# A change to a kernel

A Trainium2 kernel in raw Bass. Each change is traced through the code before it is run; then its result is given, and at the end why.

## The inputs

The reference program's inputs, by name, type and shape:

~~~text
x: float32 [32, 64, 256]
ctx_1024: float32 [32, 64, 128]
fside_BxSx2_0: float32 [32, 64, 2]
L0_xattn_Wq: float32 [256, 256]
L0_xattn_Wkv: float32 [128, 512]
L0_xattn_Wout: float32 [256, 256]
L0_xattn_bout: float32 [256]
L0_ffn_gamma: float32 [256]
L0_ffn_beta: float32 [256]
L0_ffn_mu: float32 [256, 16, 128]
L0_ffn_scale: float32 [1]
L0_ffn_W1: float32 [16, 256, 64]
L0_ffn_b1: float32 [16, 64]
L0_ffn_W2: float32 [16, 64, 256]
L0_ffn_b2: float32 [16, 256]
~~~

## The kernel

This version passes the check below. Parts that the changes do not touch are left out, as marked.

~~~python
import concourse.bass as bass
from concourse import mybir
from contextlib import ExitStack
F32 = mybir.dt.float32
F32R = mybir.dt.float32r
ALU = mybir.AluOpType
ACT = mybir.ActivationFunctionType
AX = mybir.AxisListType
P = 128
BATCH, SEQ, DIM, CDIM = 32, 64, 256, 128
TILES = BATCH * SEQ // P
KD = DIM // P
HEADS, HD = 32, 8
EXPERTS, SLOTS, HID = 16, 128, 64
ES = EXPERTS * SLOTS
AHEAD = 4
BANK = 512
LN_EPS = 1e-5
L2_EPS = 1e-12
ROPE_FREQ = (1.0, 0.01)
SAFE = 80.0
GROUPS = 4
HC = HID + 1
VC = HD + 1
VBUF = 3
NQ = 4
LATE = 5
def wait(eng, sem, value):
    if isinstance(value, int) and value <= 0:
        return
    eng.wait_ge(sem, value)
def build(nc, x, ctx_in, pos, Wq, Wkv, Wout, bout, gamma, beta, mu, scale, W1, b1, W2, b2, out):
    ctx = ExitStack()
    with ctx:
        def sb(name, *shape, dt=F32):
            return ctx.enter_context(nc.sbuf_tensor(name, list(shape), dt))
        def split(name, *shape):
            return sb(name + "_h", *shape, dt=F32R), sb(name + "_l", *shape, dt=F32R)
        def sem(name):
            return ctx.enter_context(nc.semaphore(name))
        ident = sb("ident", P, P)
# ... lines 42 to 52 left out
        boutb = sb("boutb", P, DIM)
        scaleb = sb("scaleb", P, 1)
# ... lines 55 to 65 left out
        xa = sb("xa", P, TILES, DIM)
        ctile = sb("ctile", P, 8, CDIM)
        st1 = sb("st1", P, TILES, 6)
        ln1 = sb("ln1", P, 8, TILES)
        xl = sb("xl", P, 2, DIM)
        xn = sb("xn", P, 2, DIM)
        xT = split("xT", P, 2, 3, P)
        ra = sb("ra", P, 64, 8)
        rb = sb("rb", P, 64, 8)
        qkr = sb("qkr", P, 2, DIM)
        qT = sb("qT", P, 2, P)
        kT = sb("kT", P, 2, 4, P)
        vw = sb("vw", P, VBUF, 2, HEADS // 2, 2 * VC)
# ... lines 79 to 82 left out
        on = sb("on", P, DIM)
# ... lines 84 to 95 left out
        gT = split("gT", P, EXPERTS // 2, P)
        esT = sb("esT", 96, P, dt=F32R)
        bank = [ctx.enter_context(nc.psum_tensor(f"bank{i}", [P, BANK], F32)) for i in range(8)]
        x_loaded = [sem("x_loaded0"), sem("x_loaded1")]
        wqkv_loaded = sem("wqkv_loaded")
        small_loaded = sem("small_loaded")
        wo_loaded = sem("wo_loaded")
        pos_loaded = sem("pos_loaded")
        mu_loaded = sem("mu_loaded")
        w12_loaded = sem("w12_loaded")
        wb_loaded = sem("wb_loaded")
        ctx_loaded = [sem("ctx_loaded0"), sem("ctx_loaded1"), sem("ctx_loaded2")]
        bout_loaded = sem("bout_loaded")
        ident_step = sem("ident_step")
        consts_pool = sem("consts_pool")
        consts_dve = sem("consts_dve")
        ang_step = sem("ang_step")
        ang_ready = sem("ang_ready")
        sin_ready = sem("sin_ready")
# ... lines 115 to 117 left out
        muss_clamped = sem("muss_clamped")
# ... lines 119 to 121 left out
        rb_ready = sem("rb_ready")
# ... lines 123 to 130 left out
        st1_ready = sem("st1_ready")
        var1_step = sem("var1_step")
        var1_ready = sem("var1_ready")
        r1_step = sem("r1_step")
        r1_ready = sem("r1_ready")
        xn_ready = sem("xn_ready")
# ... lines 137 to 142 left out
        ropeab_done = sem("ropeab_done")
        qk_roped = sem("qk_roped")
        v_ready = sem("v_ready")
        q_filled = sem("q_filled")
        k_filled = sem("k_filled")
        q_ready = sem("q_ready")
        k0_ready = sem("k0_ready")
        k1_ready = sem("k1_ready")
        hmask_step = sem("hmask_step")
# ... lines 152 to 157 left out
        pT_ready = sem("pT_ready")
# ... lines 159 to 207 left out
        x_d = x.rearrange("b s d -> (b s) d").rearrange("(t p) d -> p t d", p=P)
# ... lines 209 to 211 left out
        def row(v, n):
            return v.rearrange("(a d) -> a d", a=1).broadcast_to([P, n])
        PER = BANK // (2 * HC)
        HG = [range(i, min(i + PER, EXPERTS)) for i in range(0, EXPERTS, PER)]
        GG = [(HG[i][0], HG[min(i + 1, len(HG) - 1)][-1] + 1) for i in range(0, len(HG), 2)]
        LB0 = (0, 1, 2, 5)
        HB = (4, 5, 0, 1, 2, 3)
        GB = (6, 4)
        NT = 16
        def flat(t):
            return (t if isinstance(t, bass.AP) else t[:]).rearrange("p a b -> p (a b)")
        wqkv_raw = flat(pT)[:, 0:(KD + 2) * DIM].rearrange("p (k n) -> p k n", n=DIM)
# ... lines 224 to 232 left out
        XW = EXPERTS * 2 * HC
# ... lines 234 to 239 left out
        def _(sp):
            def load_ctx(i, t0, t1):
                wait(sp, xT_filled, t1 - 8)
                sp.dma_start(ctile[:, t0 % 8:t0 % 8 + t1 - t0, :], ctx_d[:, t0:t1, :]).then_inc(ctx_loaded[i], 16)
            def turn_blocks(t):
                sp.wait_ge(eblk_ready, t * 4 + 4)
                wait(sp, g_filled, t * 2)
                for a in range(4):
                    for m in range(4):
                        sp.dma_start(eT[32 * m:32 * m + 32, a], eblk[32 * a:32 * a + 32, m]).then_inc(eT_loaded, 16)
            def store(t, p):
                sp.wait_ge(yo_ready, t + 1)
                sp.dma_start(out_d[:, t, :], yo[:, p, :]).then_inc(stored[p], 16)
            sp.dma_start(xa[:, 0:AHEAD, :], x_d[:, 0:AHEAD, :]).then_inc(x_loaded[0], 16)
            load_ctx(0, 0, 8)
            sp.dma_start(posb[:], pos_d).then_inc(pos_loaded, 16)
            sp.dma_start(wqkv_raw[:, 0:KD, :], Wq.rearrange("(k p) n -> p k n", p=P)).then_inc(wqkv_loaded, 16)
            sp.dma_start(wqkv_raw[:, KD:KD + 2, :], Wkv.rearrange("p (k n) -> p k n", k=2)).then_inc(wqkv_loaded, 16)
            sp.dma_start(xa[:, AHEAD:TILES, :], x_d[:, AHEAD:TILES, :]).then_inc(x_loaded[1], 16)
            sp.dma_start(scaleb[:], row(scale, 1)).then_inc(small_loaded, 16)
            sp.dma_start(boutb[:], row(bout, DIM)).then_inc(bout_loaded, 16)
            for k in range(KD):
                sp.dma_start(w1_raw[:, k * 1024:(k + 1) * 1024].rearrange("p (e h) -> p e h", h=HID),
                             W1[:, k * P:(k + 1) * P, :].rearrange("e p h -> p e h")).then_inc(w12_loaded, 16)
            sp.dma_start(w2_raw.rearrange("p (k d) -> p k d", d=DIM),
                         W2.rearrange("e h d -> (e h) d").rearrange("(k p) d -> p k d", p=P)).then_inc(w12_loaded, 16)
            sp.dma_start(wo[:], Wout.rearrange("(k p) n -> p k n", p=P)).then_inc(wo_loaded, 16)
            sp.dma_start(mu_raw[:], mu.rearrange("(k p) e s -> p k (e s)", p=P)).then_inc(mu_loaded, 16)
            load_ctx(1, 8, 12)
            load_ctx(2, 12, 16)
            sp.wait_ge(mu_ready, NQ * KD)
            sp.dma_start(b1b.rearrange("p e h -> p (e h)"), row(b1.rearrange("e h -> (e h)"), EXPERTS * HID))\
                .then_inc(wb_loaded, 16)
            sp.wait_ge(b2_cleared, 2)
            for r in (0, 32, 64):
                sp.dma_start(b2s[r:r + EXPERTS, :], b2).then_inc(wb_loaded, 16)
            sp.dma_start(gammab, row(gamma, DIM)).then_inc(wb_loaded, 16)
            sp.dma_start(betab, row(beta, DIM)).then_inc(wb_loaded, 16)
            for t in range(TILES):
                turn_blocks(t)
                if t:
                    store(t - 1, (t - 1) % 2)
            store(TILES - 1, 1)
            for p in range(2):
                sp.wait_ge(stored[p], 16 * TILES // 2)
        @block.gpsimd
        def _(pool):
# ... lines 287 to 293 left out
            g.memset(threehalf[:], 1.5).then_inc(consts_pool, 1)
            g.memset(b2s[:], 0.0).then_inc(b2_cleared, 1)
            g.memset(es3[:], 0.0).then_inc(b2_cleared, 1)
            pool.wait_ge(consts_pool, 4)
            def rsqrt(a, r, tmp, step, base):
                n = r.shape[1]
                g.tensor_tensor(tmp[0], a, mhalf[:, 0:n], ALU.pow).then_inc(step, 1)
                g.tensor_tensor(tmp[2], a, mhalf[:, 0:n], ALU.mult).then_inc(step, 1)
                pool.wait_ge(step, base + 1)
                g.tensor_tensor(tmp[1], tmp[0], tmp[0], ALU.mult).then_inc(step, 1)
                pool.wait_ge(step, base + 3)
                g.tensor_tensor(tmp[1], tmp[1], tmp[2], ALU.mult).then_inc(step, 1)
                pool.wait_ge(step, base + 4)
                g.tensor_tensor(tmp[1], tmp[1], threehalf[:, 0:n], ALU.add).then_inc(step, 1)
                pool.wait_ge(step, base + 5)
                return g.tensor_tensor(r, tmp[0], tmp[1], ALU.mult)
            def norm_x(t):
                wait(pool, xT_filled, t - 1)
                g.tensor_scalar(xn[:, t % 2, :], xa[:, t, :], ln1[:, 4, t].unsqueeze(1), ln1[:, 6, t].unsqueeze(1),
                                ALU.subtract, ALU.mult).then_inc(xn_ready, 1)
            def add_bout(t):
                g.tensor_tensor(xa[:, t, :], xa[:, t, :], boutb[:], ALU.add).then_inc(xb_ready, 1)
            def rope_sums(t):
                pool.wait_ge(ropeab_done, t * 2 + 2)
                wait(pool, q_filled, t)
                for e in range(2):
                    g.tensor_tensor(qkr[:].rearrange("p a (n e) -> p (a n) e", e=2)[:, :, e],
                                    ra[:].rearrange("p h (c e) -> p (h c) e", e=2)[:, :, e],
                                    rb[:].rearrange("p h (c e) -> p (h c) e", e=2)[:, :, 1 - e],
                                    ALU.add).then_inc(qk_roped, 1)
            def deviations(L, t0, t1, step, base, done):
                rsqrt(L[:, 5, t0:t1], L[:, 6, t0:t1], (L[:, 1, t0:t1], L[:, 3, t0:t1], L[:, 7, t0:t1]), step, base)\
                    .then_inc(done, 1)
            def split_pool(raw, halves, base, done):
                high, low = halves
                g.tensor_copy(high, raw).then_inc(split_step, 1)
                pool.wait_ge(split_step, base + 1)
                g.tensor_tensor(low, raw, high.bitcast(F32), ALU.subtract).then_inc(done, 1)
            def split_w(j):
                raw, halves, c = (w1_raw, w1, j) if j < NQ else (w2_raw, w2, j - NQ)
                if j == 0:
                    pool.wait_ge(w12_loaded, 48)
                cols = slice(c * BANK, (c + 1) * BANK)
                split_pool(raw[:, cols], [flat(h)[:, cols] for h in halves], j, w12_ready)
            def square_mu(c):
                if c == 0:
                    pool.wait_ge(mu_loaded, 16)
                cols = slice(c * BANK, (c + 1) * BANK)
                for k in range(KD):
                    g.tensor_tensor(musq[k][:, cols], mu_raw[:, k, cols], mu_raw[:, k, cols], ALU.mult)\
                        .then_inc(musq_ready, 1)
                pool.wait_ge(musq_ready, c * 3 + 2)
                g.tensor_tensor(musq[0][:, cols], musq[0][:, cols], musq[1][:, cols], ALU.add).then_inc(musq_ready, 1)
            def mu_norms():
                pool.wait_ge(muss_clamped, NQ)
                R = [mu_r[:, i, :] for i in range(5)]
# ... lines 350 to 364 left out
            def step(s, *work):
                if s + 1 < TILES:
                    rope_sums(s + 1)
                if s + 3 < TILES:
                    norm_x(s + 3)
                    add_bout(s + 3)
                for what, at in work:
                    what(*at)
            pool.wait_ge(var1_ready, 1)
            deviations(ln1, 0, AHEAD, r1_step, 0, r1_ready)
            pool.wait_ge(r1_ready, 1)
            norm_x(0)
            norm_x(1)
            rope_sums(0)
            norm_x(2)
            pool.wait_ge(bout_loaded, 16)
            for t in range(3):
                add_bout(t)
            step(0, (split_w, (0,)), (split_w, (1,)))
            pool.wait_ge(var1_ready, 2)
            deviations(ln1, AHEAD, TILES, r1_step, 5, r1_ready)
            pool.wait_ge(r1_ready, 2)
            step(1, (split_w, (2,)), (split_w, (3,)), (square_mu, (0,)))
            step(2, (square_mu, (1,)), (split_w, (4,)))
            step(3, (square_mu, (2,)), (split_w, (5,)))
            step(4, (square_mu, (3,)), (split_w, (6,)))
            step(5, (split_w, (7,)), (clear_xw, ()))
            step(6)
            step(7, (mu_norms, ()))
            for c in range(NQ):
                step(8 + c, (scale_mu, (c, 0)), (scale_mu, (c, 1)))
            step(12)
            step(13)
            pool.wait_ge(var_ready, 1)
            deviations(ln2, 0, TILES - LATE, r2_step, 0, r2_ready)
# ... lines 400 to 442 left out
        @block.scalar
        def _(act):
            a = nc.scalar
            act.wait_ge(wqkv_loaded, 32)
            a.copy(flat(wqkv[0]), flat(wqkv_raw)).then_inc(wqkv_step, 1)
            act.wait_ge(ang_ready, 1)
            a.activation(ang[:], ang[:], ACT.Sin).then_inc(sin_ready, 1)
            def exp_group(t, gr):
                act.wait_ge(sub_done, t * 4 + gr + 1)
                g = pb[:, t % 2, gr].rearrange("p h k -> p (h k)")
                a.activation(g, g, ACT.Exp, scale=HD ** -0.5).then_inc(p_ready, 1)
            def pT_copy(t, gr):
                act.wait_ge(pT_filled, t * 4 + gr + 1)
                if gr == 0:
                    wait(act, o_filled, t)
                a.copy(pT[:, 4 * gr:4 * gr + 4, :].rearrange("p a b -> p (a b)"), bank[6 + gr % 2][:])\
                    .then_inc(pT_ready, 1)
            def v_copy(t):
                act.wait_ge(v_filled, t + 1)
                wait(act, o_filled, t - VBUF + 1)
                for b in range(2):
                    for j in range(2):
                        src = bank[6][64 * b:64 * b + 64, 0:DIM].rearrange(
                            "p (n j d) -> p n j d", j=2, d=HD)[:, :, j, :]
                        a.copy(vw[64 * j:64 * j + 64, t % VBUF, b, :, j * VC:j * VC + HD], src).then_inc(v_ready, 1)
            def q_copy(t):
                act.wait_ge(q_filled, t + 1)
                wait(act, s_filled, t * 4)
                a.copy(qT[:], bank[6][:, DIM:2 * DIM].rearrange("p (j n) -> p j n", j=2)).then_inc(q_ready, 1)
            def k1_copy(t):
                for j in range(4):
                    a.activation(kT[:, 1, j, :], bank[5][:, 3 * P:4 * P], ACT.Copy, scale=hmask[:, j:j + 1])\
                        .then_inc(k1_ready, 1)
            def oT_copy(t, b=5):
                act.wait_ge(onT_filled, t + 1)
                a.copy(oT[:], bank[b][:, 0:DIM]).then_inc(oT_ready, 1)
            def xT_high(t):
                act.wait_ge(xT_filled, t + 1)
                a.copy(flat(xT[0][:, t % 2]), bank[7][:, 0:3 * P]).then_inc(xT_split, 1)
# ... lines 482 to 484 left out
            def step(s, norms=None):
                if s >= 1:
                    pT_copy(s - 1, 3)
                if norms is not None:
                    rb_copy(norms)
                exp_group(s, 0)
                if s + 2 < TILES:
                    xT_high(s + 2)
                if s + 1 < TILES:
                    v_copy(s + 1)
                else:
                    act.wait_ge(w12_ready, 2 * NQ)
                    sumsq(0, 0)
                    xlT_high(0)
                exp_group(s, 1)
                if s + 1 < TILES:
                    q_copy(s + 1)
                    k1_copy(s + 1)
                pT_copy(s, 0)
                exp_group(s, 2)
                if s >= 1:
                    oT_copy(s - 1)
                pT_copy(s, 1)
                exp_group(s, 3)
                pT_copy(s, 2)
            def sumsq(t, p):
                act.wait_ge(xl_ready, t + 1)
                a.activation(sq, xl[:, p, :], ACT.Square, accum_out=ss[:, p:p + 1]).then_inc(ss_ready, 1)
            def slot_exps(t, p, chunks=range(4), banks=HB):
                if 0 in chunks:
                    act.wait_ge(rn_ready, t + 1)
                    wait(act, es_ready, t)
                for c in chunks:
                    act.wait_ge(l_filled, t * 4 + c + 1)
                    a.activation(eb[:, 4 * c:4 * c + 4, :].rearrange("p a b -> p (a b)"), bank[banks[c]][:], ACT.Exp,
                                 scale=rn[:, p:p + 1], bias=nshift[:]).then_inc(e_ready, 1)
# ... lines 521 to 527 left out
            def gT_high(t):
                act.wait_ge(esT_filled, t + 1)
                a.copy(esT[:], bank[7][0:96, 0:P]).then_inc(esT_split, 1)
                for c in range(2):
                    act.wait_ge(g_filled, t * 2 + c + 1)
                    a.copy(gT[0][:, 4 * c:4 * c + 4, :].rearrange("p a b -> p (a b)"), bank[GB[c]][:])\
                        .then_inc(gT_split, 1)
# ... lines 535 to 540 left out
                gT_high(s)
                if sums:
                    sumsq(s + 2, p)
            act.wait_ge(consts_dve, 3)
            xT_high(0)
            v_copy(0)
            xT_high(1)
            q_copy(0)
            act.wait_ge(hmask_step, 2)
            k1_copy(0)
            a.activation(warm[:], hmask[:, 0:1], ACT.Exp).then_inc(warmed, 1)
            for s in range(TILES):
                step(s, s - 8 if 8 <= s < 8 + NQ else None)
            act.wait_ge(shift_ready, 1)
            slot_exps(0, 0, (0, 1), LB0)
            pT_copy(TILES - 1, 3)
# ... lines 557 to 564 left out
        @block.vector
        def _(dve):
            v = nc.vector
            v.memset(vw[:].rearrange("p a b c d -> p (a b c d)"), 0.0).then_inc(consts_dve, 1)
            dve.wait_ge(consts_dve, 1)
            for j in range(2):
                v.memset(vw[64 * j:64 * j + 64].rearrange("p a b c d -> p (a b c) d")[:, :, j * VC + HD], 1.0)\
                    .then_inc(consts_dve, 1)
            def moments(st, L, t0, t1, var_scale, var_bias, step, base, done):
                L = [L[:, i, t0:t1] for i in range(8)]
                st = [st[:, t0:t1, i] for i in range(6)]
                v.tensor_tensor(L[0], st[1], st[4], ALU.add).then_inc(step, 1)
                v.tensor_tensor(L[1], st[1], st[4], ALU.subtract).then_inc(step, 1)
                v.tensor_tensor(L[2], st[2], st[5], ALU.add).then_inc(step, 1)
                dve.wait_ge(step, base + 3)
                v.tensor_scalar(L[4], L[0], 0.5, None, ALU.mult).then_inc(step, 1)
                v.tensor_tensor(L[3], L[1], L[1], ALU.mult).then_inc(step, 1)
                dve.wait_ge(step, base + 5)
                v.tensor_scalar(L[3], L[3], DIM / 4.0, None, ALU.mult).then_inc(step, 1)
                dve.wait_ge(step, base + 6)
                v.tensor_tensor(L[2], L[2], L[3], ALU.add).then_inc(step, 1)
                dve.wait_ge(step, base + 7)
                v.tensor_scalar(L[5], L[2], var_scale / DIM, var_bias, ALU.mult, ALU.add).then_inc(done, 1)
            dve.wait_ge(x_loaded[0], 16)
            for t in range(AHEAD):
                v.bn_stats(st1[:, t, :], xa[:, t, :]).then_inc(st1_ready, 1)
            dve.wait_ge(st1_ready, AHEAD)
            moments(st1, ln1, 0, AHEAD, 1.0, LN_EPS, var1_step, 0, var1_ready)
            PI = 3.141592653589793
            PI32 = 3.1415925
            TURN_HI, ROUND = 6.28125, 12582912.0
            TURN_LO = 2 * PI - TURN_HI
# ... lines 597 to 614 left out
            def xT_low(t):
                dve.wait_ge(xT_split, t + 1)
                v.tensor_tensor(flat(xT[1][:, t % 2]), bank[7][:, 0:3 * P], flat(xT[0][:, t % 2]).bitcast(F32), ALU.subtract)\
                    .then_inc(xT_ready, 1)
            def rope_products(t):
                dve.wait_ge(qk_filled, t + 1)
                src = bank[4][:].rearrange("p (h c) -> p h c", c=8)
                v.tensor_tensor(ra[:], src, cosb[:, t, :].unsqueeze(1).broadcast_to([P, 64, 8]), ALU.mult)\
                    .then_inc(ropeab_done, 1)
                v.tensor_tensor(rb[:], src, sinb[:, t, :].unsqueeze(1).broadcast_to([P, 64, 8]), ALU.mult)\
                    .then_inc(ropeab_done, 1)
            def k_copy(t):
                dve.wait_ge(k_filled, t + 1)
                v.tensor_tensor(kT[:, 0], bank[4][:, 3 * P:4 * P].unsqueeze(1).broadcast_to([P, 4, P]),
                                hmask[:].unsqueeze(2).broadcast_to([P, 4, P]), ALU.mult).then_inc(k0_ready, 1)
            def softmax_max(t, gr):
                dve.wait_ge(s_filled, t * 4 + gr + 1)
                v.reduce_max(mx[:, gr, :], bank[gr][:].rearrange("p (h k) -> p h k", k=SEQ), AX.X)\
                    .then_inc(max_done, 1)
            def softmax_sub(t, gr):
                dve.wait_ge(max_done, t * 4 + gr + 1)
                v.tensor_tensor(pb[:, t % 2, gr], bank[gr][:].rearrange("p (h k) -> p h k", k=SEQ),
                                mx[:, gr, :].unsqueeze(2).broadcast_to([P, 8, SEQ]), ALU.subtract)\
                    .then_inc(sub_done, 1)
            def normalise(t):
                dve.wait_ge(o_filled, t + 1)
                o = bank[4][:, 0:HEADS * VC].rearrange("p (h c) -> p h c", c=VC)
                v.reciprocal(rc[:], o[:, :, HD]).then_inc(rc_done, 1)
                dve.wait_ge(rc_done, t + 1)
                v.tensor_tensor(on[:].rearrange("p (h d) -> p h d", d=HD), o[:, :, 0:HD],
                                rc[:].unsqueeze(2).broadcast_to([P, HEADS, HD]), ALU.mult).then_inc(on_ready, 1)
            def residual(t, b=5):
                dve.wait_ge(a_filled, t + 1)
                dve.wait_ge(xb_ready, t + 1)
                v.tensor_tensor(xa[:, t, :], bank[b][:, 0:DIM], xa[:, t, :], ALU.add).then_inc(x1_ready, 1)
            def stats(t):
                dve.wait_ge(x1_ready, t + 1)
                v.bn_stats(st2[:, t, :], xa[:, t, :]).then_inc(st2_ready, 1)
            def mu_clamp(q):
                dve.wait_ge(muss_ready, q + 1)
                v.tensor_scalar(mu_r[:, 0, 4 * q:4 * q + 4], bank[7][:, 3 * P:3 * P + 4], L2_EPS * L2_EPS, None, ALU.max)\
                    .then_inc(muss_clamped, 1)
            def step(s, norms=None):
                if s + 1 < TILES:
                    rope_products(s + 1)
                softmax_max(s, 0)
                softmax_sub(s, 0)
                if s + 1 == TILES:
                    xlT_copy(0)
                    clamp(0, 0)
                softmax_max(s, 1)
                if s >= 2:
                    residual(s - 2)
                softmax_sub(s, 1)
                if s + 2 < TILES:
                    xT_low(s + 2)
                if norms is not None:
                    mu_clamp(norms)
                softmax_max(s, 2)
                softmax_sub(s, 2)
                if s >= 1:
                    normalise(s - 1)
                if s + 1 < TILES:
                    k_copy(s + 1)
                softmax_max(s, 3)
                softmax_sub(s, 3)
                if s >= 2:
                    stats(s - 2)
# ... lines 683 to 691 left out
            def xlT_copy(t):
                dve.wait_ge(xlT_split, t + 1)
                v.tensor_tensor(flat(xlT[1]), bank[6][:, 0:DIM], flat(xlT[0]).bitcast(F32), ALU.subtract)\
                    .then_inc(xlT_ready, 1)
            dve.wait_ge(wqkv_step, 1)
            v.tensor_tensor(flat(wqkv[1]), flat(wqkv_raw), flat(wqkv[0]).bitcast(F32), ALU.subtract)\
                .then_inc(wqkv_ready, 1)
            xT_low(0)
            dve.wait_ge(sin_ready, 1)
            for e in range(2):
# ... lines 702 to 705 left out
                v.tensor_scalar(dst.rearrange("p t c f -> p (t c) f"), ang[:, 1].rearrange("p t c f -> p (t c) f"),
                                1.0 - 2.0 * e, None, ALU.mult).then_inc(rope_ready, 1)
            dve.wait_ge(x_loaded[1], 16)
            for t in range(AHEAD, AHEAD + 6):
                v.bn_stats(st1[:, t, :], xa[:, t, :]).then_inc(st1_ready, 1)
            dve.wait_ge(rope_ready, 4)
            rope_products(0)
            xT_low(1)
            dve.wait_ge(consts_pool, 4)
            v.reduce_sum(hmask_g[:], ident[:].rearrange("p (n d) -> p n d", d=HD), AX.X).then_inc(hmask_step, 1)
            dve.wait_ge(hmask_step, 1)
            v.reduce_sum(hmask[:], hmask_g[:].rearrange("p (g j) -> p j g", j=4), AX.X).then_inc(hmask_step, 1)
            for t in range(AHEAD + 6, TILES):
                v.bn_stats(st1[:, t, :], xa[:, t, :]).then_inc(st1_ready, 1)
                if t == AHEAD + 8:
                    dve.wait_ge(hmask_step, 2)
                    k_copy(0)
            for s in range(TILES - 1):
                if s == 1:
                    dve.wait_ge(st1_ready, TILES)
                    moments(st1, ln1, AHEAD, TILES, 1.0, LN_EPS, var1_step, 7, var1_ready)
                if s == 2:
                    dve.wait_ge(small_loaded, 16)
                    v.tensor_scalar(nshift[:], scaleb[:], -1.0, None, ALU.mult).then_inc(shift_step, 1)
                    dve.wait_ge(shift_step, 1)
                    v.tensor_tensor(nshift[:], nshift[:], scaleb[:], ALU.min).then_inc(shift_step, 1)
                    dve.wait_ge(shift_step, 2)
                    v.tensor_scalar(nshift[:], nshift[:], SAFE, 0.0, ALU.add, ALU.min).then_inc(shift_ready, 1)
                step(s, s - 3 if 3 <= s < 3 + NQ else None)
                if s == TILES - 4:
                    dve.wait_ge(st2_ready, TILES - LATE)
                    moments(st2, ln2, 0, TILES - LATE, 1 + LN_EPS, LN_EPS * LN_EPS, var_step, 0, var_ready)
# ... lines 738 to 836 left out
        def _(pe):
# ... lines 838 to 842 left out
                return mm(o, a[0], b[0], start=False, stop=last)
            def transpose_x(t):
                pe.wait_ge(xn_ready, t + 1)
                pe.wait_ge(ctx_loaded[0 if t < 8 else t // 4 - 1], 16)
                if t == 1:
                    pe.wait_ge(xT_ready, 1)
                wait(pe, pT_ready, (t - 2) * 4)
                for k in range(KD):
                    nc.tensor.transpose(bank[7][:, k * P:(k + 1) * P], xn[:, t % 2, k * P:(k + 1) * P], ident[:])
                nc.tensor.transpose(bank[7][:, 2 * P:3 * P], ctile[:, t % 8, :], ident[:]).then_inc(xT_filled, 1)
            def project_qk(t):
                pe.wait_ge(xT_ready, t + 1)
                if t <= 2:
                    wait(pe, ropeab_done, t * 2)
                wait(pe, on_ready, t - 2)
                wait(pe, k0_ready, t)
                for k in range(KD):
                    mm3(bank[4][:, 0:DIM], [h[:, t % 2, k, :] for h in xT], [h[:, k, :] for h in wqkv],
                        first=(k == 0), last=(k == KD - 1))
                mm3(bank[4][:, DIM:2 * DIM], [h[:, t % 2, KD, :] for h in xT], [h[:, KD, :] for h in wqkv])\
                    .then_inc(qk_filled, 1)
            def project_v(t):
                wait(pe, pT_ready, (t - 1) * 4 - 1)
                if t == 1:
                    pe.wait_ge(v_ready, 4)
                mm3(bank[6][:, 0:DIM], [h[:, t % 2, KD, :] for h in xT], [h[:, KD + 1, :] for h in wqkv])\
                    .then_inc(v_filled, 1)
            def transpose_kq(t):
                pe.wait_ge(qk_roped, t * 2 + 2)
                if t == 0:
                    pe.wait_ge(ropeab_done, 2)
                nc.tensor.transpose(bank[4][:, 3 * P:4 * P], qkr[:, 1, 0:P], ident[:]).then_inc(k_filled, 1)
                wait(pe, x1_ready, t - 2)
                nc.tensor.transpose(bank[5][:, 3 * P:4 * P], qkr[:, 1, P:2 * P], ident[:])
                pe.wait_ge(v_ready, t * 4 + 4)
                for j in range(2):
                    m = nc.tensor.transpose(bank[6][:, (2 + j) * P:(3 + j) * P], qkr[:, 0, j * P:(j + 1) * P],
                                            ident[:])
                m.then_inc(q_filled, 1)
            def logits(t):
                pe.wait_ge(q_ready, t + 1)
                pe.wait_ge(k0_ready, t + 1)
                pe.wait_ge(k1_ready, t * 4 + 4)
                wait(pe, sub_done, t * 4)
                for half in range(2):
                    for b in range(2):
                        for g in range(GROUPS):
                            rows, cols = slice(32 * g, 32 * g + 32), slice(64 * b, 64 * b + 64)
                            m = mm(bank[g][cols, 256 * half:256 * half + 256].rearrange("p (j n) -> p j n", j=4),
                                   qT[rows, half, cols], kT[rows, half, :, cols], start=True, stop=True)
                            if half and b:
                                m.then_inc(s_filled, 1)
            def transpose_p(t, gr):
                pe.wait_ge(p_ready, t * 4 + gr + 1)
                if gr == 0:
                    pe.wait_ge(q_ready, min(t + 2, TILES))
                    if t + 1 == TILES:
                        pe.wait_ge(xlT_ready, 1)
                if gr == 1:
                    pe.wait_ge(xT_ready, min(t + 3, TILES))
                    if 3 <= t < 3 + NQ:
                        pe.wait_ge(muss_clamped, t - 2)
                if gr >= 2:
                    pe.wait_ge(pT_ready, t * 4 + gr - 1)
                for i in range(4):
                    m = nc.tensor.transpose(bank[6 + gr % 2][:, i * P:(i + 1) * P],
                                            pb[:, t % 2, gr, 2 * i:2 * i + 2, :].rearrange("p h k -> p (h k)"),
                                            ident[:])
                m.then_inc(pT_filled, 1)
# ... lines 912 to 936 left out
            def project_out(t, b=5):
                pe.wait_ge(oT_ready, t + 1)
                for k in range(KD):
                    m = mm(bank[b][:, 0:DIM], oT[:, k * P:(k + 1) * P], wo[:, k, :], start=(k == 0), stop=(k == KD - 1))
                m.then_inc(a_filled, 1)
            def mu_sums(q):
                pe.wait_ge(musq_ready, q * 3 + 3)
                for e in range(4):
                    c = 4 * q + e
                    m = mm(bank[7][:, 3 * P + e:3 * P + e + 1], musq[0][:, c * SLOTS:(c + 1) * SLOTS], ones[:, 0:1],
                           start=True, stop=True)
                m.then_inc(muss_ready, 1)
            def spread_norms(c):
                pe.wait_ge(mur_ready, 1)
                pe.wait_ge(pT_ready, (8 + c) * 4 - 1)
                for e in range(4):
                    m = mm(bank[6][:, e * SLOTS:(e + 1) * SLOTS],
                           mu_r[:, 1, 4 * c + e].unsqueeze(1).broadcast_to([P, P]), ident[:], start=True, stop=True)
                m.then_inc(rb_filled, 1)
            def step(s):
                logits(s)
                if s >= 1:
                    transpose_p(s - 1, 3)
                if 8 <= s < 8 + NQ:
                    spread_norms(s - 8)
                if s >= 2:
                    if s == 2:
                        pe.wait_ge(wo_loaded, 16)
                    project_out(s - 2)
                if s >= 1:
                    pe.wait_ge(pT_ready, s * 4)
                if 3 <= s < 3 + NQ:
                    mu_sums(s - 3)
                if s + 2 < TILES:
                    transpose_x(s + 2)
                if 8 <= s < 8 + NQ:
                    pe.wait_ge(rb_ready, s - 7)
                if s + 1 < TILES:
                    project_v(s + 1)
                else:
                    pe.wait_ge(pT_ready, s * 4 - 1)
                    transpose_xl(0, 0)
                if s >= 1:
                    attend(s - 1, 0)
                if s + 1 < TILES:
                    transpose_kq(s + 1)
                if s >= 1:
                    attend(s - 1, 2)
                if s + 1 == TILES:
                    pe.wait_ge(mu_ready, NQ * KD)
                transpose_p(s, 0)
                if s + 1 == TILES:
                    pe.wait_ge(sub_done, s * 4 + 1)
                    slot_logits(0, (0,), LB0)
                transpose_p(s, 1)
                if s >= 1:
                    transpose_o(s - 1)
                if s + 2 < TILES:
                    project_qk(s + 2)
                if s + 1 == TILES:
                    pe.wait_ge(sub_done, s * 4 + 2)
                    slot_logits(0, (1,), LB0)
                transpose_p(s, 2)
# ... lines 1000 to 1069 left out
            transpose_x(0)
            pe.wait_ge(wqkv_ready, 1)
            project_qk(0)
            project_v(0)
            transpose_x(1)
            transpose_kq(0)
            project_qk(1)
            for s in range(TILES):
                step(s)
            pe.wait_ge(sub_done, TILES * 4 - 1)
# ... lines 1080 to 1100 left out
_INS = ['x', 'ctx_1024', 'fside_BxSx2_0', 'L0_xattn_Wq', 'L0_xattn_Wkv', 'L0_xattn_Wout', 'L0_xattn_bout',
        'L0_ffn_gamma', 'L0_ffn_beta', 'L0_ffn_mu', 'L0_ffn_scale', 'L0_ffn_W1', 'L0_ffn_b1', 'L0_ffn_W2',
        'L0_ffn_b2']
def kernel(**inputs):
# ... lines 1105 to 1110 left out
    for name in _INS:
        a = _np.ascontiguousarray(inputs[name])
        arrays[f"in_{name}"] = a
        args.append(nc.dram_tensor(f"in_{name}", a.shape, _mybir.dt.from_np(a.dtype), kind="ExternalInput").ap())
    out = nc.dram_tensor("out", (BATCH, SEQ, DIM), F32, kind="ExternalOutput").ap()
# ... lines 1116 to 1119 left out
~~~

## The check

Each version is built for the chip and then run in the instruction-level simulator with its race detector on. The run must end, and the outputs must be finite and agree with the reference within bounds. A version can fail by a data race, a semaphore race, a deadlock, NaN or inf, wrong values, a read of memory that it has not written, or a refusal by the build. The simulator fills memory that was never written with NaN and refuses most reads of bytes that still belong to an earlier tile.

## Change 1, to the kernel above

~~~diff
--- before.py
+++ after.py
@@ -25,6 +25,9 @@
 VBUF = 3
 NQ = 4
 LATE = 5
+FIRST = 2
+SUMS = 4
+SPREAD = 9
 def wait(eng, sem, value):
     if isinstance(value, int) and value <= 0:
         return
@@ -96,19 +99,19 @@
         gT = split("gT", P, EXPERTS // 2, P)
         esT = sb("esT", 96, P, dt=F32R)
         bank = [ctx.enter_context(nc.psum_tensor(f"bank{i}", [P, BANK], F32)) for i in range(8)]
-        x_loaded = [sem("x_loaded0"), sem("x_loaded1")]
+        x_loaded = [sem("x_loaded0"), sem("x_loaded1"), sem("x_loaded2")]
         wqkv_loaded = sem("wqkv_loaded")
         small_loaded = sem("small_loaded")
         wo_loaded = sem("wo_loaded")
         pos_loaded = sem("pos_loaded")
         mu_loaded = sem("mu_loaded")
-        w12_loaded = sem("w12_loaded")
+        w12_loaded = [sem("w1a_loaded"), sem("w1b_loaded"), sem("w2_loaded")]
         wb_loaded = sem("wb_loaded")
-        ctx_loaded = [sem("ctx_loaded0"), sem("ctx_loaded1"), sem("ctx_loaded2")]
+        ctx_loaded = [sem("ctx_loaded0"), sem("ctx_loaded1"), sem("ctx_loaded2"), sem("ctx_loaded3")]
         bout_loaded = sem("bout_loaded")
         ident_step = sem("ident_step")
         consts_pool = sem("consts_pool")
-        consts_dve = sem("consts_dve")
+        vw_step = sem("vw_step")
         ang_step = sem("ang_step")
         ang_ready = sem("ang_ready")
         sin_ready = sem("sin_ready")
@@ -145,6 +148,7 @@
         v_ready = sem("v_ready")
         q_filled = sem("q_filled")
         k_filled = sem("k_filled")
+        k1_filled = sem("k1_filled")
         q_ready = sem("q_ready")
         k0_ready = sem("k0_ready")
         k1_ready = sem("k1_ready")
@@ -250,23 +254,23 @@
             def store(t, p):
                 sp.wait_ge(yo_ready, t + 1)
                 sp.dma_start(out_d[:, t, :], yo[:, p, :]).then_inc(stored[p], 16)
-            sp.dma_start(xa[:, 0:AHEAD, :], x_d[:, 0:AHEAD, :]).then_inc(x_loaded[0], 16)
-            load_ctx(0, 0, 8)
+            sp.dma_start(xa[:, 0:FIRST, :], x_d[:, 0:FIRST, :]).then_inc(x_loaded[0], 16)
             sp.dma_start(posb[:], pos_d).then_inc(pos_loaded, 16)
-            sp.dma_start(wqkv_raw[:, 0:KD, :], Wq.rearrange("(k p) n -> p k n", p=P)).then_inc(wqkv_loaded, 16)
-            sp.dma_start(wqkv_raw[:, KD:KD + 2, :], Wkv.rearrange("p (k n) -> p k n", k=2)).then_inc(wqkv_loaded, 16)
-            sp.dma_start(xa[:, AHEAD:TILES, :], x_d[:, AHEAD:TILES, :]).then_inc(x_loaded[1], 16)
-            sp.dma_start(scaleb[:], row(scale, 1)).then_inc(small_loaded, 16)
-            sp.dma_start(boutb[:], row(bout, DIM)).then_inc(bout_loaded, 16)
+            load_ctx(0, 0, 2)
+            sp.dma_start(xa[:, FIRST:AHEAD, :], x_d[:, FIRST:AHEAD, :]).then_inc(x_loaded[1], 16)
+            load_ctx(1, 2, 8)
+            sp.dma_start(xa[:, AHEAD:TILES, :], x_d[:, AHEAD:TILES, :]).then_inc(x_loaded[2], 16)
             for k in range(KD):
                 sp.dma_start(w1_raw[:, k * 1024:(k + 1) * 1024].rearrange("p (e h) -> p e h", h=HID),
-                             W1[:, k * P:(k + 1) * P, :].rearrange("e p h -> p e h")).then_inc(w12_loaded, 16)
+                             W1[:, k * P:(k + 1) * P, :].rearrange("e p h -> p e h")).then_inc(w12_loaded[k], 16)
+            sp.dma_start(boutb[:], row(bout, DIM)).then_inc(bout_loaded, 16)
             sp.dma_start(w2_raw.rearrange("p (k d) -> p k d", d=DIM),
-                         W2.rearrange("e h d -> (e h) d").rearrange("(k p) d -> p k d", p=P)).then_inc(w12_loaded, 16)
+                         W2.rearrange("e h d -> (e h) d").rearrange("(k p) d -> p k d", p=P)).then_inc(w12_loaded[2], 16)
+            sp.dma_start(scaleb[:], row(scale, 1)).then_inc(small_loaded, 16)
             sp.dma_start(wo[:], Wout.rearrange("(k p) n -> p k n", p=P)).then_inc(wo_loaded, 16)
             sp.dma_start(mu_raw[:], mu.rearrange("(k p) e s -> p k (e s)", p=P)).then_inc(mu_loaded, 16)
-            load_ctx(1, 8, 12)
-            load_ctx(2, 12, 16)
+            load_ctx(2, 8, 12)
+            load_ctx(3, 12, 16)
             sp.wait_ge(mu_ready, NQ * KD)
             sp.dma_start(b1b.rearrange("p e h -> p (e h)"), row(b1.rearrange("e h -> (e h)"), EXPERTS * HID))\
                 .then_inc(wb_loaded, 16)
@@ -294,6 +298,11 @@
             g.memset(threehalf[:], 1.5).then_inc(consts_pool, 1)
             g.memset(b2s[:], 0.0).then_inc(b2_cleared, 1)
             g.memset(es3[:], 0.0).then_inc(b2_cleared, 1)
+            g.memset(vw[:].rearrange("p a b c d -> p (a b c d)"), 0.0).then_inc(vw_step, 1)
+            pool.wait_ge(vw_step, 1)
+            for j in range(2):
+                g.memset(vw[64 * j:64 * j + 64].rearrange("p a b c d -> p (a b c) d")[:, :, j * VC + HD], 1.0)\
+                    .then_inc(vw_step, 1)
             pool.wait_ge(consts_pool, 4)
             def rsqrt(a, r, tmp, step, base):
                 n = r.shape[1]
@@ -331,8 +340,8 @@
                 g.tensor_tensor(low, raw, high.bitcast(F32), ALU.subtract).then_inc(done, 1)
             def split_w(j):
                 raw, halves, c = (w1_raw, w1, j) if j < NQ else (w2_raw, w2, j - NQ)
-                if j == 0:
-                    pool.wait_ge(w12_loaded, 48)
+                if j in (0, 2, 4):
+                    pool.wait_ge(w12_loaded[j // 2], 16)
                 cols = slice(c * BANK, (c + 1) * BANK)
                 split_pool(raw[:, cols], [flat(h)[:, cols] for h in halves], j, w12_ready)
             def square_mu(c):
@@ -365,35 +374,36 @@
             def step(s, *work):
                 if s + 1 < TILES:
                     rope_sums(s + 1)
+                if s == 1:
+                    pool.wait_ge(var1_ready, 3)
+                    deviations(ln1, AHEAD, TILES, r1_step, 10, r1_ready)
+                    pool.wait_ge(r1_ready, 3)
                 if s + 3 < TILES:
                     norm_x(s + 3)
                     add_bout(s + 3)
                 for what, at in work:
                     what(*at)
             pool.wait_ge(var1_ready, 1)
-            deviations(ln1, 0, AHEAD, r1_step, 0, r1_ready)
-            pool.wait_ge(r1_ready, 1)
-            norm_x(0)
-            norm_x(1)
-            rope_sums(0)
+            deviations(ln1, 0, FIRST, r1_step, 0, r1_ready)
+            pool.wait_ge(var1_ready, 2)
+            deviations(ln1, FIRST, AHEAD, r1_step, 5, r1_ready)
+            pool.wait_ge(r1_ready, 2)
+            pool.wait_ge(xn_ready, 2)
             norm_x(2)
+            split_w(0)
+            split_w(1)
             pool.wait_ge(bout_loaded, 16)
-            for t in range(3):
-                add_bout(t)
-            step(0, (split_w, (0,)), (split_w, (1,)))
-            pool.wait_ge(var1_ready, 2)
-            deviations(ln1, AHEAD, TILES, r1_step, 5, r1_ready)
-            pool.wait_ge(r1_ready, 2)
-            step(1, (split_w, (2,)), (split_w, (3,)), (square_mu, (0,)))
-            step(2, (square_mu, (1,)), (split_w, (4,)))
-            step(3, (square_mu, (2,)), (split_w, (5,)))
-            step(4, (square_mu, (3,)), (split_w, (6,)))
-            step(5, (split_w, (7,)), (clear_xw, ()))
-            step(6)
-            step(7, (mu_norms, ()))
+            step(0, (add_bout, (0,)), (add_bout, (1,)), (add_bout, (2,)), (split_w, (2,)))
+            step(1, (split_w, (3,)))
+            step(2, (square_mu, (0,)))
+            step(3, (square_mu, (1,)))
+            step(4, (square_mu, (2,)))
+            step(5, (square_mu, (3,)))
+            step(6, (split_w, (4,)), (split_w, (5,)))
+            step(7, (split_w, (6,)), (split_w, (7,)))
+            step(8, (mu_norms, ()), (clear_xw, ()))
             for c in range(NQ):
-                step(8 + c, (scale_mu, (c, 0)), (scale_mu, (c, 1)))
-            step(12)
+                step(SPREAD + c, (scale_mu, (c, 0)), (scale_mu, (c, 1)))
             step(13)
             pool.wait_ge(var_ready, 1)
             deviations(ln2, 0, TILES - LATE, r2_step, 0, r2_ready)
@@ -443,6 +453,8 @@
         @block.scalar
         def _(act):
             a = nc.scalar
+            act.dma_start(wqkv_raw[:, 0:KD, :], Wq.rearrange("(k p) n -> p k n", p=P)).then_inc(wqkv_loaded, 16)
+            act.dma_start(wqkv_raw[:, KD:KD + 2, :], Wkv.rearrange("p (k n) -> p k n", k=2)).then_inc(wqkv_loaded, 16)
             act.wait_ge(wqkv_loaded, 32)
             a.copy(flat(wqkv[0]), flat(wqkv_raw)).then_inc(wqkv_step, 1)
             act.wait_ge(ang_ready, 1)
@@ -541,16 +553,17 @@
                 gT_high(s)
                 if sums:
                     sumsq(s + 2, p)
-            act.wait_ge(consts_dve, 3)
+            act.wait_ge(vw_step, 3)
             xT_high(0)
             v_copy(0)
             xT_high(1)
-            q_copy(0)
+            act.wait_ge(k_filled, 1)
+            act.wait_ge(k1_filled, 1)
             act.wait_ge(hmask_step, 2)
             k1_copy(0)
             a.activation(warm[:], hmask[:, 0:1], ACT.Exp).then_inc(warmed, 1)
             for s in range(TILES):
-                step(s, s - 8 if 8 <= s < 8 + NQ else None)
+                step(s, s - SPREAD if SPREAD <= s < SPREAD + NQ else None)
             act.wait_ge(shift_ready, 1)
             slot_exps(0, 0, (0, 1), LB0)
             pT_copy(TILES - 1, 3)
@@ -565,11 +578,6 @@
         @block.vector
         def _(dve):
             v = nc.vector
-            v.memset(vw[:].rearrange("p a b c d -> p (a b c d)"), 0.0).then_inc(consts_dve, 1)
-            dve.wait_ge(consts_dve, 1)
-            for j in range(2):
-                v.memset(vw[64 * j:64 * j + 64].rearrange("p a b c d -> p (a b c) d")[:, :, j * VC + HD], 1.0)\
-                    .then_inc(consts_dve, 1)
             def moments(st, L, t0, t1, var_scale, var_bias, step, base, done):
                 L = [L[:, i, t0:t1] for i in range(8)]
                 st = [st[:, t0:t1, i] for i in range(6)]
@@ -585,11 +593,13 @@
                 v.tensor_tensor(L[2], L[2], L[3], ALU.add).then_inc(step, 1)
                 dve.wait_ge(step, base + 7)
                 v.tensor_scalar(L[5], L[2], var_scale / DIM, var_bias, ALU.mult, ALU.add).then_inc(done, 1)
+            def stats1(t0, t1):
+                for t in range(t0, t1):
+                    v.bn_stats(st1[:, t, :], xa[:, t, :]).then_inc(st1_ready, 1)
             dve.wait_ge(x_loaded[0], 16)
-            for t in range(AHEAD):
-                v.bn_stats(st1[:, t, :], xa[:, t, :]).then_inc(st1_ready, 1)
-            dve.wait_ge(st1_ready, AHEAD)
-            moments(st1, ln1, 0, AHEAD, 1.0, LN_EPS, var1_step, 0, var1_ready)
+            stats1(0, FIRST)
+            dve.wait_ge(st1_ready, FIRST)
+            moments(st1, ln1, 0, FIRST, 1.0, LN_EPS, var1_step, 0, var1_ready)
             PI = 3.141592653589793
             PI32 = 3.1415925
             TURN_HI, ROUND = 6.28125, 12582912.0
@@ -655,7 +665,7 @@
                 v.tensor_scalar(mu_r[:, 0, 4 * q:4 * q + 4], bank[7][:, 3 * P:3 * P + 4], L2_EPS * L2_EPS, None, ALU.max)\
                     .then_inc(muss_clamped, 1)
             def step(s, norms=None):
-                if s + 1 < TILES:
+                if 0 < s and s + 1 < TILES:
                     rope_products(s + 1)
                 softmax_max(s, 0)
                 softmax_sub(s, 0)
@@ -666,12 +676,16 @@
                 if s >= 2:
                     residual(s - 2)
                 softmax_sub(s, 1)
+                if s == 0:
+                    rope_products(1)
                 if s + 2 < TILES:
                     xT_low(s + 2)
                 if norms is not None:
                     mu_clamp(norms)
                 softmax_max(s, 2)
                 softmax_sub(s, 2)
+                if s == 0:
+                    stats1(AHEAD + 4, TILES)
                 if s >= 1:
                     normalise(s - 1)
                 if s + 1 < TILES:
@@ -693,6 +707,22 @@
                 dve.wait_ge(xlT_split, t + 1)
                 v.tensor_tensor(flat(xlT[1]), bank[6][:, 0:DIM], flat(xlT[0]).bitcast(F32), ALU.subtract)\
                     .then_inc(xlT_ready, 1)
+            def norm_x(t):
+                v.tensor_scalar(xn[:, t, :], xa[:, t, :], ln1[:, 4, t].unsqueeze(1), ln1[:, 6, t].unsqueeze(1),
+                                ALU.subtract, ALU.mult).then_inc(xn_ready, 1)
+            def rope_sums(t):
+                dve.wait_ge(ropeab_done, t * 2 + 2)
+                for e in range(2):
+                    v.tensor_tensor(qkr[:].rearrange("p a (n e) -> p (a n) e", e=2)[:, :, e],
+                                    ra[:].rearrange("p h (c e) -> p (h c) e", e=2)[:, :, e],
+                                    rb[:].rearrange("p h (c e) -> p (h c) e", e=2)[:, :, 1 - e],
+                                    ALU.add).then_inc(qk_roped, 1)
+            def q_copy(t):
+                dve.wait_ge(q_filled, t + 1)
+                v.tensor_copy(qT[:], bank[6][:, DIM:2 * DIM].rearrange("p (j n) -> p j n", j=2)).then_inc(q_ready, 1)
+            dve.wait_ge(r1_ready, 1)
+            norm_x(0)
+            norm_x(1)
             dve.wait_ge(wqkv_step, 1)
             v.tensor_tensor(flat(wqkv[1]), flat(wqkv_raw), flat(wqkv[0]).bitcast(F32), ALU.subtract)\
                 .then_inc(wqkv_ready, 1)
@@ -706,24 +736,26 @@
                 v.tensor_scalar(dst.rearrange("p t c f -> p (t c) f"), ang[:, 1].rearrange("p t c f -> p (t c) f"),
                                 1.0 - 2.0 * e, None, ALU.mult).then_inc(rope_ready, 1)
             dve.wait_ge(x_loaded[1], 16)
-            for t in range(AHEAD, AHEAD + 6):
-                v.bn_stats(st1[:, t, :], xa[:, t, :]).then_inc(st1_ready, 1)
+            stats1(FIRST, AHEAD)
+            dve.wait_ge(st1_ready, AHEAD)
+            moments(st1, ln1, FIRST, AHEAD, 1.0, LN_EPS, var1_step, 7, var1_ready)
             dve.wait_ge(rope_ready, 4)
             rope_products(0)
+            rope_sums(0)
             xT_low(1)
             dve.wait_ge(consts_pool, 4)
             v.reduce_sum(hmask_g[:], ident[:].rearrange("p (n d) -> p n d", d=HD), AX.X).then_inc(hmask_step, 1)
             dve.wait_ge(hmask_step, 1)
             v.reduce_sum(hmask[:], hmask_g[:].rearrange("p (g j) -> p j g", j=4), AX.X).then_inc(hmask_step, 1)
-            for t in range(AHEAD + 6, TILES):
-                v.bn_stats(st1[:, t, :], xa[:, t, :]).then_inc(st1_ready, 1)
-                if t == AHEAD + 8:
-                    dve.wait_ge(hmask_step, 2)
-                    k_copy(0)
+            dve.wait_ge(hmask_step, 2)
+            k_copy(0)
+            q_copy(0)
+            dve.wait_ge(x_loaded[2], 16)
+            stats1(AHEAD, AHEAD + 4)
             for s in range(TILES - 1):
                 if s == 1:
                     dve.wait_ge(st1_ready, TILES)
-                    moments(st1, ln1, AHEAD, TILES, 1.0, LN_EPS, var1_step, 7, var1_ready)
+                    moments(st1, ln1, AHEAD, TILES, 1.0, LN_EPS, var1_step, 14, var1_ready)
                 if s == 2:
                     dve.wait_ge(small_loaded, 16)
                     v.tensor_scalar(nshift[:], scaleb[:], -1.0, None, ALU.mult).then_inc(shift_step, 1)
@@ -731,7 +763,7 @@
                     v.tensor_tensor(nshift[:], nshift[:], scaleb[:], ALU.min).then_inc(shift_step, 1)
                     dve.wait_ge(shift_step, 2)
                     v.tensor_scalar(nshift[:], nshift[:], SAFE, 0.0, ALU.add, ALU.min).then_inc(shift_ready, 1)
-                step(s, s - 3 if 3 <= s < 3 + NQ else None)
+                step(s, s - SUMS if SUMS <= s < SUMS + NQ else None)
                 if s == TILES - 4:
                     dve.wait_ge(st2_ready, TILES - LATE)
                     moments(st2, ln2, 0, TILES - LATE, 1 + LN_EPS, LN_EPS * LN_EPS, var_step, 0, var_ready)
@@ -843,7 +875,7 @@
                 return mm(o, a[0], b[0], start=False, stop=last)
             def transpose_x(t):
                 pe.wait_ge(xn_ready, t + 1)
-                pe.wait_ge(ctx_loaded[0 if t < 8 else t // 4 - 1], 16)
+                pe.wait_ge(ctx_loaded[t // 4 if t >= 8 else int(t >= 2)], 16)
                 if t == 1:
                     pe.wait_ge(xT_ready, 1)
                 wait(pe, pT_ready, (t - 2) * 4)
@@ -873,7 +905,7 @@
                     pe.wait_ge(ropeab_done, 2)
                 nc.tensor.transpose(bank[4][:, 3 * P:4 * P], qkr[:, 1, 0:P], ident[:]).then_inc(k_filled, 1)
                 wait(pe, x1_ready, t - 2)
-                nc.tensor.transpose(bank[5][:, 3 * P:4 * P], qkr[:, 1, P:2 * P], ident[:])
+                nc.tensor.transpose(bank[5][:, 3 * P:4 * P], qkr[:, 1, P:2 * P], ident[:]).then_inc(k1_filled, 1)
                 pe.wait_ge(v_ready, t * 4 + 4)
                 for j in range(2):
                     m = nc.tensor.transpose(bank[6][:, (2 + j) * P:(3 + j) * P], qkr[:, 0, j * P:(j + 1) * P],
@@ -900,8 +932,8 @@
                         pe.wait_ge(xlT_ready, 1)
                 if gr == 1:
                     pe.wait_ge(xT_ready, min(t + 3, TILES))
-                    if 3 <= t < 3 + NQ:
-                        pe.wait_ge(muss_clamped, t - 2)
+                    if SUMS <= t < SUMS + NQ:
+                        pe.wait_ge(muss_clamped, t - SUMS + 1)
                 if gr >= 2:
                     pe.wait_ge(pT_ready, t * 4 + gr - 1)
                 for i in range(4):
@@ -948,29 +980,31 @@
                 m.then_inc(muss_ready, 1)
             def spread_norms(c):
                 pe.wait_ge(mur_ready, 1)
-                pe.wait_ge(pT_ready, (8 + c) * 4 - 1)
+                pe.wait_ge(pT_ready, (SPREAD + c) * 4 - 1)
                 for e in range(4):
                     m = mm(bank[6][:, e * SLOTS:(e + 1) * SLOTS],
                            mu_r[:, 1, 4 * c + e].unsqueeze(1).broadcast_to([P, P]), ident[:], start=True, stop=True)
                 m.then_inc(rb_filled, 1)
             def step(s):
                 logits(s)
+                if s == 0:
+                    project_qk(1)
                 if s >= 1:
                     transpose_p(s - 1, 3)
-                if 8 <= s < 8 + NQ:
-                    spread_norms(s - 8)
+                if SPREAD <= s < SPREAD + NQ:
+                    spread_norms(s - SPREAD)
                 if s >= 2:
                     if s == 2:
                         pe.wait_ge(wo_loaded, 16)
                     project_out(s - 2)
                 if s >= 1:
                     pe.wait_ge(pT_ready, s * 4)
-                if 3 <= s < 3 + NQ:
-                    mu_sums(s - 3)
+                if SUMS <= s < SUMS + NQ:
+                    mu_sums(s - SUMS)
                 if s + 2 < TILES:
                     transpose_x(s + 2)
-                if 8 <= s < 8 + NQ:
-                    pe.wait_ge(rb_ready, s - 7)
+                if SPREAD <= s < SPREAD + NQ:
+                    pe.wait_ge(rb_ready, s - SPREAD + 1)
                 if s + 1 < TILES:
                     project_v(s + 1)
                 else:
@@ -1070,10 +1104,9 @@
             transpose_x(0)
             pe.wait_ge(wqkv_ready, 1)
             project_qk(0)
+            transpose_x(1)
             project_v(0)
-            transpose_x(1)
             transpose_kq(0)
-            project_qk(1)
             for s in range(TILES):
                 step(s)
             pe.wait_ge(sub_done, TILES * 4 - 1)
~~~

### Trace

1. The hunks, in order.
- Constants `FIRST = 2`, `SUMS = 4`, `SPREAD = 9`.
- Semaphores: `x_loaded` and `w12_loaded` become three each, `ctx_loaded` four, `consts_dve` becomes `vw_step`, `k1_filled` is new.
- SP: loads split and reordered; the `wqkv_raw` loads leave.
- Pool: gains the `vw` memsets; `split_w` waits per DMA; `deviations` in three batches; loses `norm_x(0)`, `norm_x(1)`, `rope_sums(0)`; work shifted by step.
- ACT: issues the `wqkv_raw` loads; `q_copy(0)` replaced by waits on `k_filled` and `k1_filled`; `rb_copy` at steps 9 to 12.
- DVE: `stats1` in four batches, `moments` in three; new `norm_x`, `rope_sums`, `q_copy`; `rope_products(1)` moved inside step 0; `mu_clamp` at steps 4 to 7.
- PE: new `ctx_loaded` index; `k1_filled` incremented; `project_qk(1)` moved after `logits(0)`; `transpose_x(1)` before `project_v(0)`; `SUMS` and `SPREAD` indices.

2. Loads. `ctx_loaded[t // 4 if t >= 8 else int(t >= 2)]` gives 0 for t = 0, 1; 1 for t = 2 to 7; 2 for 8 to 11; 3 for 12 to 15. These match `load_ctx(0, 0, 2)`, `(1, 2, 8)`, `(2, 8, 12)`, `(3, 12, 16)`. `load_ctx(1, 2, 8)` waits `xT_filled` at 0, skipped, onto fresh slots. `split_w(0)` and `(1)` cover columns 0 to 1023, the DMA with k = 0; `(2)` and `(3)` cover k = 1; `(4)` onward `w2_raw`, semaphore 2. Each new semaphore carries one DMA. ACT waits `wqkv_loaded` at 32, the full count of both loads.

3. Layer-norm counts. `moments` adds 7 to `var1_step`, so bases 0, 7, 14 fit; `rsqrt` adds 5 to `r1_step`, so 0, 5, 10 fit. `st1_ready` reaches 2, 4, 8 and 16 after the four batches. The second `deviations` follows `var1_ready` 2, after the first one's internal waits. DVE `norm_x(0)` reads columns 0 of `ln1` rows 4 and 6 after `r1_ready` 1. Pool `norm_x(2)` follows `r1_ready` 2; `norm_x(4)` follows `r1_ready` 3 in step 1. All consistent.

4. `xn_ready` now has two producers. Can Pool's increment meet PE's wait for 1 or 2? `pool.wait_ge(xn_ready, 2)` stands before `norm_x(2)`, so the first two are DVE's. Overwriting `xn[:, 0]` is held by `wait(pool, xT_filled, 1)`. `add_bout(0)` and `(1)` write `xa` tiles that DVE's `norm_x` read; the same `xn_ready` 2 wait orders them. The order of `add_bout` is now 3, 0, 1, 2, 4. `residual(0)` waits `xb_ready` 1, which `add_bout(3)` alone meets. Does it read `xa[:, 0]` before `add_bout(0)` has written it?

5. `residual(0)` runs in DVE step 2 after `a_filled` 1. DVE step 2 has passed `softmax_max(2, 0)`, which needs `logits(2)`, which needs `q_ready` 3, from `transpose_kq(2)`, which needs `qk_roped` 6, from Pool's `rope_sums(2)` in step 1. Pool issued `add_bout(0)`, `(1)`, `(2)`, then `split_w(2)`, then `rope_sums(2)`. That is issue order. The Trainium skill, "GPSIMD Engine Reference", warns that consecutive Pool instructions are no barrier between cores, though each core runs its queue in order on its own 16 partitions. So completion of `rope_sums(2)` on all eight cores implies each core has passed its share of `add_bout(0)`. `residual(1)` waits 2 (met by tiles 3 and 0), `residual(2)` waits 3; both lie further behind the same chain. `residual(3)` waits 4, exact. The bytes are probably covered, but the `xb_ready` count no longer names the writer, and the detector's view of this chain is not settled by the printed lines. A possible race.

6. `qk_roped` producers. DVE gives 1, 2; Pool's `rope_sums(1)` waits `ropeab_done` 4, posted by DVE later, and `q_filled` 1 for the reuse of `qkr`. `rope_products(1)` overwrites `ra`, `rb`, read by DVE's own `rope_sums(0)`; `k_copy(0)` waited `k_filled` 1, which needed `qk_roped` 2. Closed. `q_ready`: DVE gives 1; ACT's `q_copy(1)` waits `s_filled` 4, behind `logits(0)` and `q_ready` 1.

7. Bank 4 in step 0. `project_qk(1)` waits `ropeab_done` 2, `k0_ready` 1, `xT_ready` 2. `rope_products(1)` waits `qk_filled` 2. `transpose_kq(1)` writes bank 4 after `qk_roped` 4, behind `ropeab_done` 4. No collision there.

8. Bank 6 in the prologue. `v_copy(0)` reads after `v_filled` 1; `transpose_kq(0)` writes columns 256 to 511 after `v_ready` 4; DVE `q_copy(0)` reads them after `q_filled` 1. The next write is `project_v(1)`: `wait(pe, pT_ready, -1)` skipped, `v_ready` 4. Is DVE's read done? `logits(0)` earlier waited `q_ready` 1. Ordered.

9. Bank 5. `k1_copy(0)` lost the `q_filled` wait of `q_copy(0)`; `act.wait_ge(k1_filled, 1)` replaces it. Later trips still follow `q_copy(s + 1)`.

10. Bank 7 in the prologue. `transpose_x(1)` waits `xT_ready` 1, after `xT_low(0)` and `xT_high(0)`. `transpose_x(2)` in step 0 waits `xn_ready` 3; `xT_low(1)` read bank 7, and `project_qk(1)`, now just before it, waited `xT_ready` 2. `xT_high(2)` overwrites `xT[0][:, 0]`, read by `project_qk(0)` and `project_v(0)`; ACT has passed `v_filled` 1. `xT_high(3)` overwrites slot 1, read by `project_v(1)`, and `v_copy(1)` waited `v_filled` 2.

11. Cycles. Pool `norm_x(2)` needs `var1_ready` 2, from DVE after `xT_low(0)`, which needs only DVE's `norm_x(0)`. `project_qk(0)` needs `wqkv_ready`, posted before. ACT: `v_copy(0)` then `xT_high(1)`; PE issues `transpose_x(1)`, `project_v(0)`; DVE `xT_low(1)` follows `rope_sums(0)`; `transpose_kq(0)` gets `v_ready` 4. DVE step 0: `xT_low(2)` needs `xT_high(2)`, after `exp_group(0, 0)` and `xn_ready` 3, all available. Pool step 1: `rope_sums(2)` needs `rope_products(2)` in DVE step 1, after the third `moments`; `project_qk(2)` needs only `xT_ready` 3 and `k0_ready` 2. `k_copy(1)` needs `rope_sums(1)`, after `split_w(0)`, `(1)` and `bout_loaded`, pure DMA waits. `transpose_x(4)` in PE step 2 needs `norm_x(4)`, reachable. No cycle.

12. Shifted work. `mu_sums(0)` in PE step 4 needs `musq_ready` 3, Pool step 2; `mu_sums(3)` in step 7 needs Pool step 5. `muss_clamped` waits run 1 to 4 for t = 4 to 7. `mu_norms` in Pool step 8 waits 4, from DVE step 7. `spread_norms(0)` in PE step 9 needs `mur_ready`; Pool step 8 needs `rope_products(9)` and `xT_filled` 10, both earlier. `pT_ready` 35 and `rb_ready` 1 shift with `SPREAD`. Pool steps 9 to 12 and 13 leave none out. The `split_step` bases of `split_w` run 0 to 7 in order. The bodies of `rb_copy`, `scale_mu`, `clear_xw` and the tail of `mu_norms` are left out.

13. `vw`. Pool writes SBUF, legal; the second memsets follow `vw_step` 1, and ACT waits 3 before `v_copy(0)`. `attend` is left out.

14. Weighing. Counts, banks and cycles close. What stays open is `xb_ready`: the waits of `residual(0)`, `(1)`, `(2)` are met before `add_bout` of that tile is counted. Between those writes and `rope_sums(2)` Pool does wait `split_step` 3, on an instruction issued after them, so any engine-wide completion counting covers them, and per-core order covers them on the chip. That indirect chain through `qk_roped` 6 is the line that closes the riskiest access, the read of `xa[:, 0]` in `residual(0)`. The forecast is a pass, with a race on `xa` or `xb_ready` as the likeliest failure.

Verdict before the run: it passes the check (chance of passing: 62 in 100).

### Result

The version failed with a data race.

~~~text
RaceCondition: Serialization hazard (Pool instruction with Q7 core 0 writing SBUF partitions 64-79 then Pool instruction with Q7 core 4 writing SBUF partitions 64-79): the earlier instruction is Pool instruction #15 and engine Pool is only synchronized with Pool instructions through #13 when the current instruction issues; two Q7 cores both reading, or both writing, the same 16 SBUF partitions at the same time can corrupt data and hang the Pool engine (seen on trn2 hardware). Make the Pool engine wait for the earlier instruction's completion before it issues the current one.
Earlier instruction:
I-413 :  PL Memset out=[dt.float32@vw_set+110609:[[1728, 64], [18, 96]]] mode=Const constant=1065353216  update:S[vw_step]++1
Current instruction:
I-416 :  PL TensorTensor wait:S[var1_ready]>=1 out=[dt.float32@ln1_set+16:[[128, 128], [1, 2]]] in=[dt.float32@ln1_set+80:[[128, 128], [1, 2]], dt.float32@mhalf_set:[[16, 128], [1, 2]]] op=AluOpType.pow  update:S[r1_step]++1
~~~

## Trying a fix

The message names two Pool instructions with no completion wait between them. #15 is the ones memset for j = 1: offset 110609 is 64 * 1728 + 17, where 17 is `j * VC + HD`. Its operand starts at partition 64, so Q7 core 0 writes partitions 64-79. The `ALU.pow` in `deviations(ln1, 0, FIRST, ...)` starts at partition 0, so core 4 writes them there. `pool.wait_ge(vw_step, 1)` covers only the zero memset, #13; `consts_pool` and `var1_ready` do not count #15. Moving the ones memsets from DVE to Pool set this off. Pool has to wait for both of them, `vw_step` 3, before its next 128-partition instruction. A wait right behind the loop guards every later Pool instruction. No other printed Pool instruction starts above partition 0.

~~~diff
--- before.py
+++ after.py
@@ -304,4 +304,5 @@
                 g.memset(vw[64 * j:64 * j + 64].rearrange("p a b c d -> p (a b c) d")[:, :, j * VC + HD], 1.0)\
                     .then_inc(vw_step, 1)
+            pool.wait_ge(vw_step, 3)
             pool.wait_ge(consts_pool, 4)
             def rsqrt(a, r, tmp, step, base):
~~~

The zero memset and the two ones memsets give exactly 3, all issued before the wait, so it ends and orders #15 before every later Pool instruction. It adds no cycle, because none of the three depends on another engine. A fault hidden behind the first stop remains possible: the reordered `add_bout` counts on `xb_ready`, or the left-out bodies of `clear_xw` and `mu_norms`, now run in step 8. The chain through `qk_roped` 6 likely covers `xa`, so a pass is favoured. Chance of passing: 77 in 100.

The patched version passed the check.

The pass confirms that one wait on `vw_step` 3 removes the reported overlap and that no second fault stood behind it in this check; the patched version was not run on a chip. The patch cures the fault and keeps the memsets on Pool. "Pool has to wait for both of them" is too strong: the j = 0 memset starts at partition 0, but a count of 3 includes it. The wait could also stand just before the first `deviations`.

## Why change 1 failed

The deciding rule comes from the message: two Q7 cores must not both write, or both read, the same 16 partitions at once, here even in different tensors. The Trainium skill, "GPSIMD Engine Reference", agrees that consecutive Pool instructions are no barrier between cores. In the passing kernel these memsets ran on VectorE, so no Q7 core was involved.

The message says this hazard can corrupt data and hang Pool, as seen on trn2. No chip run of this version is shown.

The trace in hindsight. Step 13 stopped short: "Pool writes SBUF, legal; the second memsets follow `vw_step` 1, and ACT waits 3 before `v_copy(0)`." It checked the writer before and the next writer on ACT, but not the next Pool instruction. Step 5 cited the warning about Pool cores, then assumed that "each core runs its queue in order on its own 16 partitions". That fails for a slice starting at 64, because the cores are counted from the operand's start partition.

Step 11 is false where `project_qk(2)` "needs only `xT_ready` 3 and `k0_ready` 2": it also waits `ropeab_done` 4. Its `xT_low(0)`, "which needs only DVE's `norm_x(0)`", also needs ACT's `xT_high(0)`, which stands behind Pool's `vw_step` 3. No cycle follows from either. Step 14 is false where it says "What stays open is `xb_ready`": the order between the j = 1 memset and the first `deviations` was open too.

The `add_bout` order 3, 0, 1, 2 suspected in steps 4, 5 and 14 stays in the patched version, and the check did not object to it.

To carry over. When an instruction is moved onto Pool, compare the start partitions of its operands with those of the Pool instructions before and after it. Where different cores would both write, or both read, the same 16 partitions, even in different tensors, the earlier instruction's completion must be ordered before Pool issues the later one. A wait by the consuming engine alone does not order Pool's own cores.
